# A change to a kernel

A Trainium2 kernel in raw Bass. Each change is traced through the code before it is run; then its result is given, and at the end why.

## The inputs

From the reference program:

~~~python
kernel_name = 'mk_xattn_ffn_d2_seqx_r8_7f0c51'
~~~

The reference program's inputs, by name, type and shape:

~~~text
x: float32 [32, 128, 128]
ctx_1024: float32 [32, 77, 128]
mask_1x1xSxS2_ik0: int32 [1, 1, 128, 77]
L0_xattn_wq: float32 [1024, 128]
L0_xattn_wk: float32 [256, 128]
L0_xattn_wv: float32 [256, 128]
L0_xattn_wo: float32 [128, 1024]
L0_xattn_q_norm_w: float32 [64]
L0_xattn_k_norm_w: float32 [64]
L0_ffn_wg: float32 [8, 128]
L0_ffn_w1: float32 [8, 256, 128]
L0_ffn_w3: float32 [8, 256, 128]
L0_ffn_w2: float32 [8, 128, 256]
L1_xattn_w_q: float32 [128, 128]
L1_xattn_w_k: float32 [128, 128]
L1_xattn_w_v: float32 [128, 128]
L1_xattn_w_o: float32 [128, 128]
L1_ffn_wqkv: float32 [2, 128, 1536]
L1_ffn_q_scale: float32 [2, 64]
L1_ffn_k_scale: float32 [2, 64]
L1_ffn_wo: float32 [2, 512, 128]
L1_ffn_ln_g: float32 [2, 128]
L1_ffn_ln_b: float32 [2, 128]
L1_ffn_w1: float32 [2, 128, 682]
L1_ffn_b1: float32 [2, 682]
L1_ffn_w2: float32 [2, 341, 128]
L1_ffn_b2: float32 [2, 128]
~~~

## The kernel

This version passes the check below. Parts that the changes do not touch are left out, as marked.

~~~python
from contextlib import ExitStack
import numpy as np
import concourse.bass as bass
from concourse import mybir
F32 = mybir.dt.float32
F32R = mybir.dt.float32r
BF16 = mybir.dt.bfloat16
I32 = mybir.dt.int32
U32 = mybir.dt.uint32
ALU = mybir.AluOpType
ACT = mybir.ActivationFunctionType
AX = mybir.AxisListType
NB = 32
T = 128
D = 128
SK = 77
H0, HK0, DH0 = 16, 4, 64
NE, INTER = 8, 256
# ... lines 19 to 22 left out
HID = int(D * 4 * 2 / 3)
HC = [128, 128, HID - 256]
GB = 4
NG = NB // GB
# ... lines 27 to 31 left out
SEG = 2
NBS = NB // SEG
TB = NBS * T // 128
ROOM = NBS * T + 128
NT = TB * 2 + NE
YROWS = NT * 128
ZROWS = (NE * ROOM + 128 + 2047) // 2048 * 2048
class It:
    def __init__(self, i, phase, n, unroll, part):
        self.i, self.phase, self.n, self.unroll, self.part = i, phase, n, unroll, part
        self.static = type(i) is int
    def b(self, lag):
        if self.static and not 0 <= self.i - lag < self.n:
            return None
        return self.i - lag
    def m(self, lag, size):
        return (self.phase - lag) % size
    def seen(self, lag):
        return not self.static or self.i >= lag
    def upto(self, lag, base=0):
        last = min(self.i - lag, self.n - 1) if self.static else self.i - lag
        return last + base + 1
def pipeline(eng, n, lags, unroll, body, parts=None, between=None):
    assert lags % unroll == 0 and (n - lags) % unroll == 0
    ends = (parts or []) + [n]
    for i in range(lags):
        body(It(i, i % unroll, n, unroll, 0))
    for part, end in enumerate(ends):
        first = lags if part == 0 else ends[part - 1]
        assert (end - first) % unroll == 0
        if part > 0 and between is not None:
            between(part - 1)
        with eng.Fori(first, end - unroll + 1, unroll) as r:
            for u in range(unroll):
                body(It(r + u, u, n, unroll, part))
    for i in range(n, n + lags):
        body(It(i, i % unroll, n, unroll, len(ends) - 1))
    if between is not None:
        between(len(ends) - 1)
# ... lines 71 to 74 left out
def count(b, j=1, k=1, base=0):
    return (b + base) * k + j
def program(nc, out, x_in, ctx_in, mask_in, wq0_in, wkv0_in, wo0_in, nrm0_in, wg_in, w1e_in, w3e_in, w2e_in,
            l1_in, wqkv_in, qks_in, wol_in, lng_in, w1l_in, b1l_in, w2l_in,
            ident_in, band_in, rot_in, keyi_in, head_in):
    with ExitStack() as ctx:
# ... lines 81 to 92 left out
        R = [ctx.enter_context(nc.psum_tensor(f"slot{i}", [128, 2, 512], F32)) for i in range(4)]
        def bank(k):
            return R[k // 2][:, k % 2, :]
        X = at("X", [128, NB, D])
# ... lines 97 to 109 left out
        keyi = at("keyi", [128, GB, NE])
        zero = at("zero", [128, 512])
        upper = at("upper", [128, 128], BF16)
        onesb = at("onesb", [128, 128], BF16)
# ... lines 114 to 116 left out
        steps = at("steps", [128, NBS])
        order = at("order", [128, NE, NE])
        tile = at("tile", [128, NT])
        r_ = {}
        r_["xn"] = at("r_xn", [128, 2 * GB, 128])
# ... lines 122 to 126 left out
        r_["M"] = at("r_M", [128, 4, NE], BF16)
        r_["Ms"] = at("r_Ms", [128, SEG, NE], BF16)
        r_["red"] = at("r_red", [128, NE])
        r_["pf"] = at("r_pf", [128, 4, NE])
        r_["t"] = at("r_t", [128, 4, 2, NE])
        r_["pr"] = at("r_pr", [128, NB, 2])
        r_["ps"] = at("r_ps", [128, 2, GB, 2], U32)
        r_["pos"] = at("r_pos", [128, NB, 2], U32)
# ... lines 135 to 138 left out
        h_["gt"] = at("h_gt", [128, NE, NBS])
# ... lines 140 to 142 left out
        h_["ge"] = at("h_ge", [128, NT, NE])
        h_["et"] = at("h_et", [128, NT])
        h_["gn"] = at("h_gn", [128, NT, NE])
        h_["st"] = at("h_st", [128, NT])
        h_["of"] = at("h_of", [128, NT])
        h_["ba"] = at("h_ba", [128, NT])
        table = {}
        h_["dx"] = at("h_dx", [128, SEG, NE])
        h_["eq"] = at("h_eq", [128, 2 * NBS, NE])
        h_["sh"] = at("h_sh", [128, 2 * NBS])
        for n in ("expert", "read"):
            table[n] = at("t_" + n, [128, SEG * NT], I32)
        g_ = {}
        g_["x"] = at("b_x", [128, 4, 128])
# ... lines 157 to 183 left out
        H2 = at("H2", [128, NB, D])
# ... lines 185 to 193 left out
        a["xn"] = at("ac_xn", [128, 2, 128])
# ... lines 195 to 219 left out
        c_ = {}
        c_["yg"] = at("c_yg", [128, 4, 2, 128])
        c_["gi"] = at("c_gi", [128, 4, 2], U32)
        c_["xn"] = at("ac_xn", [128, 2, 128])
        c_["xT"] = at("c_xT", [128, 2, 128])
        c_["c"] = at("c_c", [128, 4, SK])
        c_["qT"] = [at(f"c_qT{p}", [128, 2, 128], F32R) for p in "hl"]
        c_["kh"] = at("c_kh", [128, SK], F32R)
        c_["kl"] = at("c_kl", [128, SK])
        c_["kb"] = [at(f"c_kb{p}", [128, 2, 4, SK], F32R) for p in "hl"]
        c_["vz"] = at("c_vz", [128, 4, 4, 4 * 40])
        c_["nm"] = at("c_nm", [128, 16])
        c_["p"] = at("c_p", [128, 2, 16, SK])
        c_["rcT"] = at("c_rcT", [128, 128])
        c_["pT"] = at("c_pT", [128, 16, 128])
        c_["oT"] = at("c_oT", [128, 2, 128])
        room[0] = weights_end
        Z = at("Z", [128, NB, D])
# ... lines 238 to 241 left out
        both = room[0]
# ... lines 243 to 257 left out
        f["xn"] = at("f_xn", [128, GB, 128])
        f["hn"] = at("f_hn", [128, 2, 512])
        f["hs"] = [at(f"f_h{p}", [128, 2, 512], F32R) for p in "hl"]
        f["gl"] = at("f_gl", [128, 3, 512])
        f["gt"] = at("f_gt", [128, 2, 3, 512])
        f["o"] = at("f_o", [128, 2, 512])
        xs = [nc.dram_tensor(f"routed{h}", (ZROWS, D), F32, kind="Internal").ap() for h in range(SEG)]
        ys = nc.dram_tensor("answers", (SEG * YROWS, D), F32, kind="Internal").ap()
        made = {}
        def S(name):
            if name not in made:
                made[name] = sem(name)
            return made[name]
        def load(e):
            def laid(dst, src, done):
                names = "abcd"[:len(dst.shape) - 1]
                e.dma_start(dst[:].rearrange(f"p {' '.join(names)} -> p ({' '.join(names)})"), src).then_inc(S(done), 16)
            half = NB // 2 * D
            e.dma_start(stage[:, 0, 0:1024], wq0_in).then_inc(S("stage0_in"), 16)
            e.dma_start(stage[:, 1, 0:512], wkv0_in).then_inc(S("stage1_in"), 16)
            e.dma_start(X[:, 0:NB // 2, :], x_in[:, 0:half].rearrange("p (b d) -> p b d", d=D)).then_inc(S("x0_in"), 16)
# ... lines 279 to 281 left out
            e.dma_start(X[:, NB // 2:NB, :], x_in[:, half:2 * half].rearrange("p (b d) -> p b d", d=D)).then_inc(S("x1_in"), 16)
# ... lines 283 to 290 left out
            for h in range(SEG):
                e.dma_start(xs[h].rearrange("(p r) d -> p (r d)", p=128).rearrange("p (r d) -> p r d", d=512), nothing)\
                    .then_inc(S(f"cleared{h}"), 16)
# ... lines 294 to 313 left out
        def split_dve(e):
# ... lines 315 to 324 left out
            e.memset(r_["Ms"][:], 0.0).then_inc(S("r_Ms"), 4)
# ... lines 326 to 348 left out
        def start_pool(e):
            e.wait_ge(S("eps"), 3)
            first_roots(e, 0)
            for t, pattern, partition in ((later[:], [[1, 128]], -1), (expert[:], [[1, NE]], 0), (region[:], [[ROOM, NE]], 0),
                                          (steps[:], [[128, NBS]], 0), (order[:], [[1, NE], [-1, NE]], 0), (tile[:], [[1, NT]], 0)):
                e.iota(t, pattern, base=0, channel_multiplier=partition, allow_small_or_imprecise_dtypes=True).then_inc(S("counted"), 1)
            e.memset(onesb[:], 1.0).then_inc(S("counted"), 1)
            e.wait_ge(S("counted"), 7)
            e.tensor_scalar(upper[:], later[:], 0.0, None, ALU.is_gt).then_inc(S("counted"), 1)
            e.tensor_scalar(order[:], order[:], 0.0, None, ALU.is_ge).then_inc(S("counted"), 1)
        def rows(ap, b):
            return ap[:, bass.ds(b, 1), :]
        def apart(e):
            e.sem_inc(S("apart"), 1)
        def passes(e, o, ws, xs):
            e.matmul(o, ws[1], xs[0], start=True, stop=False)
            e.matmul(o, ws[0], xs[1], start=False, stop=False)
            return e.matmul(o, ws[0], xs[0], start=False, stop=True)
        A_PART = 24
        def a_tensor(e):
# ... lines 369 to 371 left out
            def logits(b):
                e.wait_ge(S("r_v"), count(b, 2, 4))
                e.matmul(R[1][:, 1, 128:128 + NE], r_["xT"][:], wg[:], start=True, stop=True).then_inc(S("r_p"), 1)
            def body(it):
                b = it.b(2)
                if b is not None:
                    if it.seen(4):
                        e.wait_ge(S("ac_oTe"), it.upto(4))
                    if it.static:
                        if it.seen(2):
                            e.wait_ge(S("ac_v"), it.upto(2))
# ... lines 383 to 388 left out
                if b is not None:
                    p = it.m(1, 2)
                    if it.seen(5):
                        e.wait_ge(S("ac_add"), it.upto(5))
                    if it.static:
                        if it.seen(2):
                            e.wait_ge(S("a_ev"), nth(it.upto(2), 3, 3))
                    if it.seen(1):
                        e.wait_ge(S("ac_xl"), it.upto(1))
                    if it.seen(2):
                        e.wait_ge(S("a_kTe"), it.upto(2))
# ... lines 400 to 405 left out
                if b is not None:
                    for half, slot in ((0, 2), (1, 3)):
                        if half == 0:
                            if it.seen(3):
                                e.wait_ge(S("ac_expa"), it.upto(3))
                        else:
                            if it.seen(3):
                                e.wait_ge(S("ac_expb"), it.upto(3))
# ... lines 414 to 419 left out
                if b is not None:
                    if it.seen(2):
                        e.wait_ge(S("a_qTe"), it.upto(2))
                    e.wait_ge(S("ac_cl"), count(b))
                    passes(e, R[1][0:SK, 0, :], [c[:, it.m(1, 4), :] for c in a["c"]], [w[:] for w in wkv0])\
                        .then_inc(S("a_pj"), 1)
                b5 = it.b(5)
                if b5 is not None:
                    if it.seen(2):
                        e.wait_ge(S("a_qTe"), it.upto(2))
                    if it.static and it.seen(4):
# ... lines 431 to 436 stand in the diff
                    e.wait_ge(S("a_kTe"), count(b))
                    for half, slot in ((0, 2), (1, 3)):
                        if half == 0:
                            if it.seen(3):
                                e.wait_ge(S("ac_pTa"), it.upto(3))
                        else:
                            if it.seen(3):
                                e.wait_ge(S("ac_pTb"), it.upto(3))
                        if half == 1 and b5 is not None:
                            logits(b5)
                        for k in range(4):
                            c = 4 * half + k
                            mm = e.matmul(R[slot][:, k // 2, 2 * SK * (k % 2):2 * SK * (k % 2) + 2 * SK],
                                          a["qT"][:, c, :], a["kb"][:, it.m(2, 2), c // 2, :], start=True, stop=True)
                        mm.then_inc(S(("ac_Sa", "ac_Sb")[half]), 1)
# ... lines 452 to 474 stand in the diff
                        if it.seen(2):
                            e.wait_ge(S("a_qTe"), it.upto(2))
                        if it.seen(4):
                            e.wait_ge(S("ac_oTe"), it.upto(4))
# ... lines 479 to 487 left out
                if it.b(0) is not None or it.b(1) is not None:
                    if it.seen(1):
                        e.wait_ge(S("a_ev"), nth(it.upto(1), 3, 3))
                b = it.b(0)
                if b is not None:
                    e.wait_ge(S("ac_xn"), count(b))
                    e.transpose(R[0][:, 1, 384:512], a["xn"][:, it.m(0, 2), :], ident[:]).then_inc(S("ac_xTp"), 1)
# ... lines 495 to 502 left out
                if b is not None:
                    if it.seen(1):
                        e.wait_ge(S("a_ev"), nth(it.upto(1), 3, 3))
                    if it.static:
                        if it.seen(5):
                            e.wait_ge(S("ac_add"), it.upto(5))
                    e.wait_ge(S("ac_oTe"), count(b))
# ... lines 510 to 512 left out
                if it.static and it.i == 3:
                    e.wait_ge(S("late_in"), 16 * N_LATE)
            def totals(h):
                e.wait_ge(S("ac_oTe"), (A_PART - 3 if h == 0 else NB))
                e.wait_ge(S("r_Ms"), 4 + NBS * (h + 1))
                e.matmul(R[1][:, 1, 192:192 + NE], onesb[:], r_["Ms"][:, h, :], start=True, stop=True).then_inc(S("r_n"), 1)
                e.wait_ge(S("r_nr"), h + 1)
            pipeline(e, NB, 8, 8, body, [A_PART], totals)
        def a_scalar(e):
            def body(it):
                b = it.b(2)
                if b is not None:
                    e.wait_ge(S("a_qT"), count(b))
                    e.activation(a["qT"][:].rearrange("p (a c) t -> p a (c t)", a=2), R[1][:], ACT.Copy).then_inc(S("a_qTe"), 1)
# ... lines 527 to 552 left out
                if b is not None:
                    e.wait_ge(S("ac_PV"), count(b))
                    e.activation(a["oT"][:, it.m(3, 2), :, :].rearrange("p (a c) t -> p a (c t)", a=2), R[1][:], ACT.Copy)\
                        .then_inc(S("ac_oTe"), 1)
# ... lines 557 to 560 left out
                if it.static and 2 <= it.i <= 3:
                    split_expert_act(e, it.i - 2)
            pipeline(e, NB, 8, 4, body, [A_PART])
# ... lines 564 to 574 left out
        def layernorm(e, src, dst, b, m):
            return e.tensor_scalar(dst[:, m:m + 1, :], rows(src, b), mv[:, bass.ds(b, 1), 0:1].rearrange("p a b -> p (a b)"),
                                   rs[:, bass.ds(b, 1)], ALU.subtract, ALU.mult)
        def a_vector(e):
# ... lines 579 to 590 left out
            def chosen(b):
                e.wait_ge(S("r_v"), count(b, 4, 4))
                e.tensor_copy(r_["id"][:, bass.ds(b - 3, GB), :], r_["ix"][:, :, 0:2]).then_inc(S("r_g"), 4)
                e.tensor_tensor(r_["dl"][:, bass.ds(b - 3, GB)], r_["mx"][:, :, 1], r_["mx"][:, :, 0], ALU.subtract)\
                    .then_inc(S("r_dl"), 4)
                e.wait_ge(S("r_g"), step(b, 1))
                e.tensor_tensor(r_["oh"][:].rearrange("p a b k -> p (a b) k"),
                                r_["id"][:, bass.ds(b - 3, GB), :].rearrange("p a b -> p (a b)").unsqueeze(2).to_broadcast([128, 2 * GB, NE]),
                                expert[:].unsqueeze(1).to_broadcast([128, 2 * GB, NE]), ALU.is_equal).then_inc(S("r_g"), 4)
                e.wait_ge(S("r_g"), step(b, 2))
                e.tensor_tensor(r_["M"][:], r_["oh"][:, :, 0, :], r_["oh"][:, :, 1, :], ALU.add).then_inc(S("r_M"), 4)
            def places(b, h, p):
                e.wait_ge(S("r_pf"), count(b))
                e.tensor_tensor(r_["pf"][:], R[1][:, 1, 160:192].rearrange("p (a b) -> p a b", b=NE),
                                region[:].unsqueeze(1).to_broadcast([128, GB, NE]), ALU.add).then_inc(S("r_ps"), 4)
                e.tensor_reduce(r_["red"][:], r_["M"][:].rearrange("p a b -> p b a"), AX.X, ALU.add).then_inc(S("r_g"), 4)
                e.wait_ge(S("r_ps"), count(b))
                for k in range(2):
                    i = e.tensor_tensor(r_["t"][:, :, k, :], r_["oh"][:, :, k, :], r_["pf"][:], ALU.mult)
                i.then_inc(S("r_g"), 4)
                e.wait_ge(S("r_g"), step(b, 3))
                e.tensor_tensor(r_["Ms"][:, h, :], r_["Ms"][:, h, :], r_["red"][:], ALU.add).then_inc(S("r_Ms"), 4)
                e.wait_ge(S("r_g"), step(b, 4))
                e.tensor_reduce(r_["pr"][:, bass.ds(b - 3, GB), :], r_["t"][:], AX.X, ALU.add).then_inc(S("r_g"), 16)
                e.wait_ge(S("r_g"), step(b, 8))
                e.tensor_copy(r_["ps"][:, p, :, :], r_["pr"][:, bass.ds(b - 3, GB), :]).then_inc(S("r_at"), 4)
            def tables(h):
                w = h_
                n = slice(NT * h, NT * h + NT)
                e.wait_ge(S("r_n"), h + 1)
                e.tensor_tensor(w["gt"][:], R[1][:, 1, 192:192 + NE].unsqueeze(2).to_broadcast([128, NE, NBS]),
                                steps[:].unsqueeze(1).to_broadcast([128, NE, NBS]), ALU.is_gt).then_inc(S("r_nr"), 1)
# ... lines 623 to 629 left out
                e.tensor_tensor(w["ge"][:], tile[:].unsqueeze(2).to_broadcast([128, NT, NE]),
                                w["cu"][:].unsqueeze(1).to_broadcast([128, NT, NE]), ALU.is_ge).then_inc(S("h_"), 1)
                e.wait_ge(S("h_"), 9 * h + 4)
                e.tensor_reduce(w["et"][:], w["ge"][:], AX.X, ALU.add).then_inc(S("h_"), 1)
                e.tensor_tensor(w["gn"][:], w["ge"][:], w["nt"][:].unsqueeze(1).to_broadcast([128, NT, NE]), ALU.mult).then_inc(S("h_"), 1)
                e.wait_ge(S("h_"), 9 * h + 6)
                e.tensor_reduce(w["st"][:], w["gn"][:], AX.X, ALU.add).then_inc(S("h_"), 1)
                e.tensor_scalar(table["expert"][:, n], w["et"][:], float(NE - 1), None, ALU.min).then_inc(S("r_tab"), 1)
# ... lines 638 to 642 left out
                e.scalar_tensor_tensor(out=w["ba"][:], in0=w["et"][:], scalar=float(ROOM), in1=w["of"][:], op0=ALU.mult, op1=ALU.add)\
                    .then_inc(S("r_tab"), 1)
                e.wait_ge(S("r_tab"), 3 * h + 2)
                e.tensor_scalar(table["read"][:, n], w["ba"][:], float(NE * ROOM), None, ALU.min).then_inc(S("r_tab"), 1)
# ... lines 647 to 650 left out
            def answers(h):
                w = h_
                b = slice(NBS * h, NBS * h + NBS)
                flat2 = lambda t: t[:, b, :].rearrange("p a b -> p (a b)")
                e.wait_ge(S("h_dx"), 2 * h + 2)
                e.tensor_tensor(w["eq"][:], flat2(r_["id"]).unsqueeze(2).to_broadcast([128, 2 * NBS, NE]),
                                expert[:].unsqueeze(1).to_broadcast([128, 2 * NBS, NE]), ALU.is_equal).then_inc(S("r_w"), 1)
                e.wait_ge(S("r_w"), 4 * h + 1)
                e.tensor_tensor(w["eq"][:], w["eq"][:], w["dx"][:, h, :].unsqueeze(1).to_broadcast([128, 2 * NBS, NE]), ALU.mult)\
                    .then_inc(S("r_w"), 1)
                e.wait_ge(S("r_w"), 4 * h + 2)
                e.tensor_reduce(w["sh"][:], w["eq"][:], AX.X, ALU.add).then_inc(S("r_w"), 1)
                e.wait_ge(S("r_w"), 4 * h + 3)
                e.scalar_tensor_tensor(out=flat2(r_["pos"]), in0=w["sh"][:], scalar=float(h * YROWS), in1=flat2(r_["pr"]),
                                       op0=ALU.add, op1=ALU.add).then_inc(S("r_w"), 1)
            def sums(b, half):
                h = slice(8 * half, 8 * half + 8)
                e.wait_ge(S(("ac_expa", "ac_expb")[half]), count(b))
                e.tensor_reduce(a["sum"][:, h], a["p"][:, h, :], AX.X, ALU.add).then_inc(S("a_sum"), 1)
                e.wait_ge(S("a_sum"), count(b, 1 + 2 * half, 4))
                e.reciprocal(a["rc"][:, h], a["sum"][:, h]).then_inc(S("a_sum"), 1)
            def body(it):
                b = it.b(0)
                if b is not None:
                    layernorm(e, X, a["xn"], b, it.m(0, 2)).then_inc(S("ac_xn"), 1)
                b5 = it.b(5)
                if b5 is not None:
                    m = it.m(5, 4)
                    e.wait_ge(S("ac_rs"), count(b5))
                    if past(b5 - 8):
                        e.wait_ge(S(f"r_sc{it.m(5, 8)}"), 4 * (b5 - it.m(5, 8)))
                    apart(e)
                    layernorm(e, X, r_["xn"], b5, it.m(5, 8)).then_inc(S("r_v"), 1)
# ... lines 684 to 688 left out
                if b5 is not None:
                    e.wait_ge(S("r_p"), count(b5, 1, 2))
                    e.tensor_copy(r_["xT"][:], R[1][:, 1, 0:128]).then_inc(S("r_v"), 1)
# ... lines 692 to 694 left out
                if b5 is not None:
                    e.wait_ge(S("r_p"), count(b5, 2, 2))
                    apart(e)
                    e.max(r_["mx"][:, m, :], R[1][:, 1, 128:128 + NE]).then_inc(S("r_v"), 1)
# ... lines 699 to 707 stand in the diff
                    e.tensor_reduce(a["ssk"][0:SK, :], a["sqk"][0:SK, :].rearrange("p (h d) -> p h d", d=DH0),
                                    AX.X, ALU.add).then_inc(S("a_var"), 1)
                    e.wait_ge(S("a_var"), count(b, 1, 4))
# ... lines 711 to 759 left out
                if it.static and it.i < NB // ST:
# ... lines 761 to 766 left out
            pipeline(e, NB, 16, 8, body, [A_PART], tables)
            for h in range(SEG):
                answers(h)
# ... lines 770 to 778 left out
            e.bn_aggr(agg[:, 0, :], st[:, 0, :]).then_inc(ag, 1)
            e.wait_ge(ag, count(b, j + 1, k, base))
            e.tensor_tensor(rows(mv, b), agg[:, 0:1, :], eps[:, 0:1, :], ALU.add).then_inc(vs, 1)
        def root(e, b):
# ... lines 783 to 805 stand in the diff
                b = it.b(1)
                if b is not None:
                    e.wait_ge(S("a_ev"), count(b, 2, 3))
                    if past(b - 1):
# ... lines 810 to 823 left out
                    normalize(e, a, slice(0, 8), SK).then_inc(S("ac_na"), 1)
                b = it.b(1)
                if b is not None:
                    e.wait_ge(S("a_var"), count(b, 4, 4))
# ... lines 828 to 833 stand in the diff
                    root(e, b).then_inc(S("ac_rs"), 1)
                if it.static and it.i < NB // ST - 1:
                    first_roots(e, it.i + 1)
# ... lines 837 to 843 stand in the diff
                e.wait_ge(S("a_pj"), count(it.i - 4, 2, 3))
            e.tensor_copy(t["c"][0][:, m:m + 1, :], rows(ctx_sb, b)).then_inc(S("ac_ch"), 1)
            e.wait_ge(S("ac_ch"), count(b))
            apart(e)
            e.tensor_tensor(t["c"][1][:, m:m + 1, :], rows(ctx_sb, b), t["c"][0][:, m:m + 1, :].bitcast(F32),
                            ALU.subtract).then_inc(S("ac_cl"), 1)
        LAST = SEG * NT - 1
        def b_tensor(e):
# ... lines 852 to 858 left out
            def body(it):
                b = it.b(0)
                if b is not None:
# ... lines 862 to 864 left out
                    e.wait_ge(S(f"b_x{m}"), 4 * (b - m) + 16)
                    e.transpose(bank(m % 2)[:, 0:128], t["x"][:, m, :], ident[:]).then_inc(S("b_T1"), 1)
                b = it.b(1)
                if b is not None:
                    q = it.m(1, 2)
                    if it.m(1, 4) == 0:
                        e.load(expert_of[it.m(1, 8):it.m(1, 8) + 4], table["expert"][0:1, bass.ds(b, 4)])
# ... lines 872 to 875 left out
                    passes(e, bank(2 + q), [x[:, q, :] for x in t["xT"]],
                           [w[:, bass.ds(k, 1), :].rearrange("p a b -> p (a b)") for w in w13]).then_inc(S("b_H"), 1)
# ... lines 878 to 887 left out
                if b is not None:
# ... lines 889 to 893 left out
                    for c in range(2):
                        mm = e.matmul(bank(6 + q)[:, 0:128], t["gT"][:, q, c, :], w2e[:, bass.ds(2 * k + c, 1), :].rearrange("p a b -> p (a b)"),
                                      start=(c == 0), stop=(c == 1))
                    mm.then_inc(S("b_Y"), 1)
            pipeline(e, SEG * NT, 8, 8, body)
        def b_scalar(e):
# ... lines 900 to 920 left out
            pipeline(e, SEG * NT, 4, 4, body)
        def b_vector(e):
            t = g_
            def body(it):
# ... lines 925 to 938 left out
                if b is not None:
                    m = it.m(3, 4)
                    e.wait_ge(S("b_Y"), count(b))
                    if past(b - 4):
                        e.wait_ge(S(f"b_out{m}"), 4 * (b - m))
                    e.tensor_copy(t["y"][:, m, :], bank(6 + m % 2)[:, 0:128]).then_inc(S("b_ye"), 1)
            pipeline(e, SEG * NT, 4, 4, body)
        def b_sync(e):
            t = g_
            def body(it):
                b = it.b(0)
                if b is not None:
                    m = it.m(0, 4)
                    k = e.value_load(table["read"][0:1, bass.ds(b, 1)], min_val=0, max_val=NE * ROOM)
                    if past(b - 4):
                        e.wait_ge(S("b_T1"), count(b - 4))
                    e.dma_start(t["x"][:, m, :], xs[it.part][bass.ds(k, 128), :]).then_inc(S(f"b_x{m}"), 16)
                b = it.b(8)
                if b is not None:
                    m = it.m(8, 4)
                    e.wait_ge(S("b_ye"), count(b))
                    e.dma_start(ys[bass.ds(b * 128, 128), :], t["y"][:, m, :]).then_inc(S(f"b_out{m}"), 16)
            def routed(h):
                if h < SEG:
                    e.wait_ge(S("r_tab"), 3 * h + 3)
                    for j in range(2 * GB):
                        e.wait_ge(S(f"r_sc{j}"), 16 * (NBS // GB) * (h + 1))
            def between(part):
                if part + 1 < SEG:
                    routed(part + 1)
            routed(0)
            pipeline(e, SEG * NT, 8, 4, body, [NT], between)
        d_weights = ((0, slice(0, 1536), wqkv[0], 48), (1, slice(0, 1536), wqkv[1], 48),
                     (0, slice(0, 2 * HID), w1l[0], 64), (0, slice(2 * HID, 4 * HID), w1l[1], 64))
        def split_layers_act(e, n):
            half, cols, (hi, _), value = d_weights[n]
            e.wait_ge(S(f"stage{half}_in"), value)
            e.activation(hi[:], stage[:, half, cols], ACT.Copy).then_inc(S("high"), 1)
# ... lines 977 to 980 left out
        def c_tensor(e):
            t = c_
# ... lines 983 to 985 left out
            def body(it):
                for half, slot in ((0, 2), (1, 3)):
                    b = it.b(5)
                    if b is not None:
                        if half == 0:
                            if it.seen(6):
                                e.wait_ge(S("ac_pTb"), it.upto(6, NB))
                        else:
                            if it.seen(5):
                                e.wait_ge(S("ac_pTa"), it.upto(5, NB))
# ... lines 996 to 1001 left out
                    if b is not None:
                        e.wait_ge(S("c_sp"), count(b, 1, 3))
                        e.wait_ge(S("c_sp"), count(b, 3, 3))
                        if half == 0:
                            if it.seen(5):
                                e.wait_ge(S("ac_expa"), it.upto(5, NB))
                        else:
                            if it.seen(5):
                                e.wait_ge(S("ac_expb"), it.upto(5, NB))
# ... lines 1011 to 1021 left out
                if b is not None:
                    if it.seen(4):
                        e.wait_ge(S("c_sp"), nth(it.upto(4), 3, 3))
# ... lines 1025 to 1030 left out
                if it.b(5) is not None or it.b(2) is not None or it.b(6) is not None:
                    if it.seen(6):
                        e.wait_ge(S("ac_oTe"), it.upto(6, NB))
                    if it.seen(3):
                        e.wait_ge(S("ac_xh"), it.upto(3, NB))
                    if it.seen(7):
                        e.wait_ge(S("ac_add"), it.upto(7, NB))
# ... lines 1038 to 1052 left out
                if b is not None:
                    e.wait_ge(S("ac_xn"), count(b, base=NB))
                    e.transpose(R[0][:, 1, 128:256], t["xn"][:, it.m(2, 2), :], ident[:]).then_inc(S("ac_xTp"), 1)
                b = it.b(6)
                if b is not None:
                    e.wait_ge(S("ac_oTe"), count(b, base=NB))
                    e.matmul(R[0][:, 1, 256:384], t["oT"][:, it.m(6, 2), :], l1[:, 3, :], start=True, stop=True)\
                        .then_inc(S("ac_wo"), 1)
            pipeline(e, NB, 8, 4, body)
        def c_scalar(e):
            t = c_
# ... lines 1064 to 1066 left out
            def body(it):
# ... lines 1068 to 1079 left out
                if b is not None:
                    e.wait_ge(S("c_proj"), count(b))
                    e.activation(t["qT"][0][:, it.m(3, 2), :], R[0][:, 0, 0:128], ACT.Copy, scale=float(DH1) ** -0.5)
# ... lines 1083 to 1090 left out
                if it.static and 0 <= it.i <= 3:
                    split_layers_act(e, it.i)
            pipeline(e, NB, 8, 4, body)
        def c_vector(e):
            t = c_
# ... lines 1096 to 1103 left out
            def body(it):
                b = it.b(2)
                if b is not None:
                    e.wait_ge(S("c_rs"), count(b))
                    layernorm(e, X, t["xn"], b, it.m(2, 2)).then_inc(S("ac_xn"), 1)
# ... lines 1109 to 1113 left out
                if b is not None:
                    m = it.m(1, 4)
                    e.wait_ge(S(f"r_sc{m}"), 8 * (b - m) + 32 + 4 * NB)
                    for k in range(2):
                        if k == 1:
                            e.wait_ge(S("c_mix"), count(b, 1, 2))
                        e.scalar_tensor_tensor(out=rows(X, b), in0=t["yg"][:, m, k:k + 1, :], scalar=r_["w"][:, k, bass.ds(b, 1)],
# ... lines 1121 to 1130 left out
                if b is not None:
                    e.wait_ge(S("ac_v"), count(b, base=NB))
                    e.scalar_tensor_tensor(out=t["qT"][1][:, it.m(3, 2), :], in0=R[0][:, 0, 0:128], scalar=float(DH1) ** -0.5,
# ... lines 1134 to 1150 left out
                if b3 is not None:
# ... lines 1152 to 1154 left out
                    e.tensor_tensor(t["oT"][:, it.m(5, 2), :], R[0][:, 1, 0:128], t["rcT"][:], ALU.mult).then_inc(S("ac_oTe"), 1)
# ... lines 1156 to 1165 left out
                if it.static and 0 <= it.i <= 3:
                    split_layers_dve(e, it.i)
                if it.static and it.i in (1, 2):
                    l = it.i - 1
                    e.tensor_tensor(T1[:, l, :, :], rot[:, 0, :, :], qks[:, l, 0, :, :], ALU.mult).then_inc(S("d_con"), 1)
                    e.tensor_tensor(T2[:, l, :, :], rot[:, 1, :, :], qks[:, l, 1, :, :], ALU.mult).then_inc(S("d_con"), 1)
            pipeline(e, NB, 8, 4, body)
# ... lines 1173 to 1179 stand in the diff
                    m = it.m(0, 4)
                    if past(b - 4):
                        e.wait_ge(S("c_mix"), count(b - 4, 2, 2))
                    apart(e)
                    e.tensor_copy(c_["gi"][:, m, :], r_["pos"][:, bass.ds(b, 1), :].rearrange("p a b -> p (a b)")).then_inc(S("c_gi"), 1)
                    e.wait_ge(S("c_gi"), count(b))
                    apart(e)
                    for k in range(2):
                        e.indirect_dma_start(c_["yg"][:, m, k, :], None, ys[:, :],
                                             bass.IndirectOffsetOnAxis(ap=c_["gi"][:, m, k:k + 1], axis=0)).then_inc(S(f"r_sc{m}"), 16)
                b = it.b(1)
                if b is not None:
                    e.wait_ge(S("c_st"), count(b, 3, 3))
                    root(e, b).then_inc(S("c_rs"), 1)
                b = it.b(2)
                if b is not None:
# ... lines 1196 to 1198 left out
                    apart(e)
                    e.tensor_copy(c_["c"][:, m:m + 1, :], rows(ctx_sb, b)).then_inc(S("ac_ch"), 1)
                b = it.b(6)
# ... lines 1202 to 1208 stand in the diff
            e.dma_start(stage[:, 1, 0:1536], wqkv_in[:, 1536:3072]).then_inc(S("stage1_in"), 16)
            e.wait_ge(S("split"), 5)
            e.dma_start(stage[:, 0, 0:4 * HID], w1l_in).then_inc(S("stage0_in"), 16)
# ... lines 1212 to 1223 left out
        def da_tensor(e, l):
# ... lines 1225 to 1228 left out
            def body(it):
                b = it.b(2)
                if b is not None:
# ... lines 1232 to 1236 left out
                    if it.seen(4):
                        e.wait_ge(S("d_max"), nth(it.upto(4, B), 2, 2))
# ... lines 1239 to 1242 left out
                    if it.seen(2):
                        e.wait_ge(S("d_hl"), it.upto(2, B))
                    if it.seen(6):
                        e.wait_ge(S("d_add"), it.upto(6, B))
                    passes(e, R[1][:, 0, :], x, [w[:, 1024:1536] for w in wqkv[l]]).then_inc(S("d_vp"), 1)
                b = it.b(3)
                if b is not None:
                    if it.seen(4):
                        e.wait_ge(S("d_exp"), it.upto(4, B))
# ... lines 1252 to 1257 left out
                if b is not None:
                    if it.seen(5):
                        e.wait_ge(S("d_div"), nth(it.upto(5, B), 2, 2))
# ... lines 1261 to 1265 left out
                if b is not None:
                    if it.seen(6):
                        e.wait_ge(S("d_oTe"), it.upto(6, B))
# ... lines 1269 to 1282 left out
                if it.b(5) is not None or it.b(1) is not None:
                    if it.seen(2):
                        e.wait_ge(S("d_v"), it.upto(2, B))
                    if it.static:
                        if it.seen(2):
                            e.wait_ge(S("d_hl"), it.upto(2, B))
                        if it.seen(6):
                            e.wait_ge(S("d_add"), it.upto(6, B))
# ... lines 1291 to 1307 left out
            pipeline(e, NB, 8, 4, body)
        def da_scalar(e, l):
# ... lines 1310 to 1347 left out
            pipeline(e, NB, 8, 4, body)
        def da_vector(e, l):
            t, B = d, NB * l
            da_start(e, l)
            def body(it):
# ... lines 1353 to 1362 left out
                if b is not None and l == 0:
                    e.tensor_scalar(rows(Z, b), rows(X, b), mv[:, bass.ds(b, 1), 0:1].rearrange("p a b -> p (a b)"),
                                    rs[:, bass.ds(b, 1)], ALU.subtract, ALU.mult).then_inc(S("d_zn"), 1)
# ... lines 1366 to 1386 left out
                if b is not None:
                    e.wait_ge(S("d_S"), count(b, base=B))
                    if it.seen(2):
                        e.wait_ge(S("d_rot"), nth(it.upto(2, B), 3, 3))
# ... lines 1391 to 1395 left out
                b6 = it.b(6)
                if b6 is not None:
                    m = it.m(6, 4)
                    e.wait_ge(S(f"d_h2_{m}"), 8 * (b6 + B) + 32 - 8 * m)
                    apart(e)
                    e.bn_stats(st[:, 0, :], rows(H2, b6)).then_inc(S("ac_bn"), 1)
# ... lines 1402 to 1407 left out
                b5 = it.b(5)
                if b5 is not None:
                    e.wait_ge(S("d_wo"), count(b5, base=B))
                    e.tensor_tensor(rows(Z, b5), rows(Z, b5), R[1][:, 0:1, 0:128], ALU.add).then_inc(S("d_add"), 1)
                if b6 is not None:
                    stats_tail(e, b6, S("ac_bn"), S("ac_ag"), S("ac_ve"), base=B + 2 * NB)
            pipeline(e, NB, 8, 4, body)
        def da_pool(e, l):
# ... lines 1416 to 1435 left out
            pipeline(e, NB, 8, 4, body)
        def da_sync(e, l):
# ... lines 1438 to 1442 left out
            def body(it):
                b = it.b(0)
                if b is not None:
# ... lines 1446 to 1449 left out
                    if it.seen(4):
                        e.wait_ge(S("d_zT"), it.upto(4, B))
                        apart(e)
                    e.dma_start(d["z"][:, m:m + 1, 0:64], Z[:, bass.ds(b, 1), 0:64]).then_inc(S(f"d_z_{m}"), 16)
                    e.dma_start(d["z"][1:128, m:m + 1, 64:128], Z[0:127, bass.ds(b, 1), 64:128]).then_inc(S(f"d_z_{m}"), 16)
                b = it.b(5)
                if b is not None:
                    s = S(f"d_h2_{it.m(5, 4)}")
                    e.wait_ge(S("d_add"), count(b, base=B))
                    e.dma_start(H2[:, bass.ds(b, 1), 0:64], Z[:, bass.ds(b, 1), 0:64]).then_inc(s, 16)
                    e.dma_start(H2[1:128, bass.ds(b, 1), 64:128], Z[0:127, bass.ds(b, 1), 64:128]).then_inc(s, 16)
            pipeline(e, NB, 8, 4, body)
# ... lines 1462 to 1464 left out
        def df_tensor(e, l):
# ... lines 1466 to 1469 left out
            def body(it):
                for c, n in enumerate(HC):
# ... lines 1472 to 1482 left out
                    if b is not None and c == 0:
# ... lines 1484 to 1486 left out
                        for j in range(GB):
# ... lines 1488 to 1494 left out
                    if b is not None and c == 0:
# ... lines 1496 to 1498 left out
                        for j in range(GB):
                            mm = e.transpose(R[0][:, 0, 128 * j:128 * j + 128], t["xn"][:, j, :], ident[:])
                        mm.then_inc(S("f_xT"), 1)
            pipeline(e, NG, 4, 2, body)
        def df_scalar(e, l):
# ... lines 1504 to 1518 left out
            pipeline(e, NG, 4, 2, body)
        def df_vector(e, l):
# ... lines 1521 to 1524 left out
            def body(it):
                for c, n in enumerate(HC):
# ... lines 1527 to 1534 left out
                    if b is not None and c == 0:
                        for j in range(GB):
                            bj = b * GB + j
                            i = e.tensor_scalar(t["xn"][:, j:j + 1, :], rows(H2, bj),
                                                mv[:, bass.ds(bj, 1), 0:1].rearrange("p a b -> p (a b)"), rs[:, bass.ds(bj, 1)],
# ... lines 1540 to 1542 left out
                    if b is not None and c == 0:
                        zr = Z[:, bass.ds(b * GB, GB), :]
                        e.wait_ge(S("f_y"), count(b, base=B))
                        e.tensor_tensor(zr, zr, R[0][:, 1, :].rearrange("p (a b) -> p a b", b=128), ALU.add).then_inc(S("f_add"), 1)
                        if l == DEPTH - 1:
                            m = it.m(2, 2)
                            e.wait_ge(S("f_add"), count(b, base=B))
                            if not (it.static and it.i < 4):
                                e.wait_ge(S(f"out{m}"), 8 * (b - m))
                            e.tensor_tensor(t["o"][:, m, :].rearrange("p (a b) -> p a b", b=128), zr, X[:, bass.ds(b * GB, GB), :],
# ... lines 1553 to 1565 left out
            pipeline(e, NG, 4, 2, body)
        def df_sync(e):
            def body(it):
                b = it.b(2)
                if b is not None:
                    m = it.m(2, 2)
                    e.wait_ge(S("f_o"), count(b))
                    e.dma_start(out[:, bass.ds(b * 512, 512)], f["o"][:, m, :]).then_inc(S(f"out{m}"), 16)
            pipeline(e, NG, 4, 2, body)
# ... lines 1575 to 1619 left out
def lay_out(i):
    x = i["x"]
    a = {}
    a["x"] = x.transpose(1, 0, 2).reshape(T, NB * D)
    a["ctx"] = i["ctx_1024"].transpose(2, 0, 1).reshape(D, NB * SK)
    a["mask"] = i["mask_1x1xSxS2_ik0"].reshape(T, SK)
    a["wq0"] = i["L0_xattn_wq"].T
    a["wkv0"] = np.concatenate([i["L0_xattn_wk"].T, i["L0_xattn_wv"].T], axis=1)
    a["wo0"] = i["L0_xattn_wo"].T.reshape(8, 128, D).transpose(1, 0, 2).reshape(128, 8 * D)
    a["nrm0"] = np.stack([np.tile(i["L0_xattn_q_norm_w"], 2), np.tile(i["L0_xattn_k_norm_w"], 2)], axis=1)
    a["wg"] = i["L0_ffn_wg"].T
    a["w1e"] = i["L0_ffn_w1"].reshape(NE * INTER, D).T
    a["w3e"] = i["L0_ffn_w3"].reshape(NE * INTER, D).T
    a["w2e"] = i["L0_ffn_w2"].transpose(0, 2, 1).reshape(NCH, 128, D).transpose(1, 0, 2).reshape(128, NCH * D)
    a["l1"] = np.concatenate([i["L1_xattn_w_" + n].T for n in "qkvo"], axis=1)
    a["wqkv"] = i["L1_ffn_wqkv"].transpose(1, 0, 2).reshape(D, DEPTH * 1536)
    qk = np.stack([i["L1_ffn_q_scale"], i["L1_ffn_k_scale"]], axis=1)
    swapped = np.concatenate([qk[..., DL // 2:], qk[..., :DL // 2]], axis=-1)
    a["qks"] = np.tile(np.stack([qk, swapped], axis=1).reshape(1, -1), (T, 1))
# ... lines 1639 to 1661 left out
    both = lambda x, y: np.concatenate([x, y], axis=-1)
# ... lines 1663 to 1682 left out
~~~

## The check

Each version is built for the chip and then run in the instruction-level simulator with its race detector on. The run must end, and the outputs must be finite and agree with the reference within bounds. A version can fail by a data race, a semaphore race, a deadlock, NaN or inf, wrong values, a read of memory that it has not written, or a refusal by the build. The simulator fills memory that was never written with NaN and refuses most reads of bytes that still belong to an earlier tile.

## Change 1, to the kernel above

~~~diff
--- before.py
+++ after.py
@@ -431,6 +431,19 @@
                         e.wait_ge(S("ac_oTe"), it.upto(4))
                     e.wait_ge(S("r_v"), count(b5, 1, 4))
                     e.transpose(R[1][:, 1, 0:128], r_["xn"][:, it.m(5, 8), :], ident[:]).then_inc(S("r_p"), 1)
+                b6 = it.b(6)
+                if b6 is not None and it.m(6, GB) == 3:
+                    if b5 is None:
+                        e.wait_ge(S("ac_oTe"), NB)
+                    e.wait_ge(S("r_M"), count(b6))
+                    e.wait_ge(S("r_Ms"), count(b6))
+                    e.matmul(R[1][:, 1, 160:192], upper[:], r_["M"][:].rearrange("p a b -> p (a b)"), start=True, stop=False)
+                    for j in range(GB):
+                        for k in range(j):
+                            e.matmul(R[1][:, 1, 160 + NE * j:168 + NE * j], onesb[:], r_["M"][:, k, :], start=False, stop=False)
+                        mm = e.matmul(R[1][:, 1, 160 + NE * j:168 + NE * j], onesb[:], r_["Ms"][:, half_of(it, 6), :],
+                                      start=False, stop=(j == GB - 1))
+                    mm.then_inc(S("r_pf"), 4)
                 b = it.b(2)
                 if b is not None:
                     e.wait_ge(S("a_qTe"), count(b))
@@ -452,23 +465,12 @@
                 if b5 is not None:
                     if b is None:
                         logits(b5)
-                    if it.m(5, 4) == 3:
-                        e.wait_ge(S("r_M"), count(b5))
-                        e.wait_ge(S("r_Ms"), count(b5))
-                        e.wait_ge(S("r_v"), count(b5, 4, 4))
-                        e.matmul(R[1][:, 1, 160:192], upper[:], r_["M"][:].rearrange("p a b -> p (a b)"), start=True, stop=False)
-                        for j in range(GB):
-                            for k in range(j):
-                                e.matmul(R[1][:, 1, 160 + NE * j:168 + NE * j], onesb[:], r_["M"][:, k, :], start=False, stop=False)
-                            mm = e.matmul(R[1][:, 1, 160 + NE * j:168 + NE * j], onesb[:], r_["Ms"][:, it.part, :],
-                                          start=False, stop=(j == GB - 1))
-                        mm.then_inc(S("r_pf"), 4)
                 b = it.b(3)
                 if b is not None:
                     if b5 is not None:
                         e.wait_ge(S("r_v"), count(b5, 4, 4))
-                        if it.m(5, 4) == 3:
-                            e.wait_ge(S("r_ps"), count(b5))
+                    if b6 is not None and it.m(6, GB) == 3:
+                        e.wait_ge(S("r_ps"), count(b6))
                     if it.seen(1):
                         e.wait_ge(S("ac_v"), it.upto(1))
                     if it.static:
@@ -699,9 +701,11 @@
                     e.wait_ge(S("r_v"), count(b5, 3, 4))
                     apart(e)
                     e.max_index(r_["ix"][:, m, :], r_["mx"][:, m, :], R[1][:, 1, 128:128 + NE]).then_inc(S("r_v"), 1)
-                    if m == 3:
-                        chosen(b5)
-                        places(b5, it.part, it.m(8, 8) // GB)
+                b6 = it.b(6)
+                if b6 is not None and it.m(6, GB) == 3:
+                    places(b6, half_of(it, 6), it.m(9, 8) // GB)
+                if b5 is not None and m == 3:
+                    chosen(b5)
                 b = it.b(1)
                 if b is not None:
                     e.wait_ge(S("a_k"), count(b, 1, 3))
@@ -783,23 +787,25 @@
             apart(e)
             return e.tensor_tensor(rs[:, bass.ds(b, 1)], mv[:, bass.ds(b, 1), 1:2].rearrange("p a b -> p (a b)"),
                                    nhalf[:, 0:1], ALU.pow)
-        def scatter(e, it, j, lag):
-            b = it.b(lag)
+        def half_of(it, lag):
+            if it.static:
+                return (it.i - lag) // NBS
+            return (A_PART + it.phase - lag) // NBS if it.part else 0
+        def scatter(e, it):
+            b = it.b(9)
             if b is not None:
+                j = it.m(9, GB)
                 e.wait_ge(S("r_at"), b + (GB - j))
                 apart(e)
                 for k in range(2):
-                    e.indirect_dma_start(xs[it.part][:, :], bass.IndirectOffsetOnAxis(ap=r_["ps"][:, it.m(lag, 8) // GB, j, k:k + 1], axis=0),
-                                         r_["xn"][:, it.m(lag, 8), :], None).then_inc(S(f"r_sc{it.m(lag, 8)}"), 16)
+                    e.indirect_dma_start(xs[half_of(it, 9)][:, :],
+                                         bass.IndirectOffsetOnAxis(ap=r_["ps"][:, it.m(9, 8) // GB, j, k:k + 1], axis=0),
+                                         r_["xn"][:, it.m(9, 8), :], None).then_inc(S(f"r_sc{it.m(9, 8)}"), 16)
         def a_pool(e):
             e.wait_ge(S("ctx_in"), 16)
             def body(it):
                 if it.static and it.i == 7:
                     e.wait_ge(S("cleared0"), 16)
-                if it.phase % 4 > 0:
-                    scatter(e, it, it.phase % 4 - 1, 9)
-                if it.phase % 4 == 3:
-                    scatter(e, it, 3, 8)
                 b = it.b(0)
                 if b is not None:
                     split_context(e, a, it, b)
@@ -828,6 +834,7 @@
                     if past(b - 2):
                         e.wait_ge(S("ac_expb"), count(b - 2))
                     e.tensor_tensor(a["rq"][:, it.m(1, 2), :], a["vvq"][:], nhalf[:, 0:16], ALU.pow).then_inc(S("a_rq"), 1)
+                scatter(e, it)
                 b = it.b(4)
                 if b is not None:
                     e.wait_ge(S("ac_ve"), count(b))
@@ -837,7 +844,7 @@
             def cleared(h):
                 if h == 0:
                     e.wait_ge(S("cleared1"), 16)
-            pipeline(e, NB, 8, 8, body, [A_PART], cleared)
+            pipeline(e, NB, 16, 8, body, [A_PART], cleared)
         def split_context(e, t, it, b):
             m = it.m(0, 4)
             if past(it.i - 4):
@@ -1173,7 +1180,11 @@
         def c_pool(e):
             e.wait_ge(S("r_w"), 8)
             for m in range(4):
-                e.wait_ge(S(f"b_out{m}"), 16 * SEG * NT // 4)
+                e.wait_ge(S(f"b_out{m}"), 16 * NT // 4)
+            def second_half(part):
+                if part == 0:
+                    for m in range(4):
+                        e.wait_ge(S(f"b_out{m}"), 16 * SEG * NT // 4)
             def body(it):
                 b = it.b(0)
                 if b is not None:
@@ -1202,7 +1213,7 @@
                 if b is not None:
                     e.wait_ge(S("ac_ve"), count(b, base=NB))
                     root(e, b).then_inc(S("ac_rs"), 1)
-            pipeline(e, NB, 8, 4, body)
+            pipeline(e, NB, 8, 4, body, [NBS], second_half)
         def load_d(e):
             e.wait_ge(S("b_Y"), LAST + 1)
             e.dma_start(stage[:, 0, 0:1536], wqkv_in[:, 0:1536]).then_inc(S("stage0_in"), 16)
~~~

### Trace

1. The diff, hunk by hunk.
 - PE hunk 1: the `r_pf` prefix matmuls move from the `b5` group to `b6 = it.b(6)`, after the `b5` transpose and before the scores. They write `R[1][:, 1, 160:192]` and read `upper`, `onesb`, `r_["M"]`, `r_["Ms"]`; waits are `r_M`, `r_Ms`, and `ac_oTe` when `b5` is None.
 - PE hunk 2: the old block goes, with its `r_v` wait; the `r_ps` wait now counts `b6`.
 - Vector hunk: `places` runs for `b6` and `chosen` stays on `b5`; the `ps` slot becomes `it.m(9, 8) // GB`.
 - Pool hunks: `half_of` is new; every scatter is at lag 9, after `a_rq`; `a_pool` takes 16 lags instead of 8.
 - `c_pool`: starts after half of `b_out`, waiting for the rest between blocks 15 and 16.

2. Group trips on PE. `it.m(6, 4) == 3` holds at i = 9, 13, 17, 21, giving b6 = 3, 7, 11, 15. Part 1 has i = 25 and 29, giving 19 and 23; the tail has 33 and 37, giving 27 and 31. `half_of(it, 6)` returns 0 in part 0; in part 1 it is (24 + phase - 6) // 16 = 1 for phases 0 to 7; in the tail (33 - 6) // 16 = 1. Static i = 6, 7 give b6 = 0, 1, not group ends. The PE prologue of 8 keeps the register b6 at 2 or more. The halves are right.

3. Semaphore counts for the group. At i = 9, `r_M` needs 4, which `chosen(3)` gives at vector i = 8. `r_Ms` needs 4, the memset. For b6 = 7 it needs 8: memset plus `places(3)`. For 19 it needs 20 = 4 + 4·4. `totals(0)` also needs 20, after the group at i = 21, before i = 24. `chosen` and `places` still alternate per group, so the `r_g` steps keep their order. `chosen(7)` at i = 12 rewrites `M` only after `places(3)` waited for `r_pf`, so the PE reads of `M` are finished. These counts close.

4. Scatter. b = i - 9 and j = b % 4; the wait is b + 4 - j, so b = 0 to 3 all wait for 4. The `ps` slot is (b % 8) // 4; `places(3)` at i = 9 writes (9 - 9) % 8 // 4 = 0, and `places(7)` at i = 13 writes 1. `half_of(it, 9)` in part 1 is (15 + phase) // 16: 0 at phase 0 (b = 15), then 1 (b = 16 onward). With 16 static trips, the first register b is 7; the tail reaches i = 47 and b = 31 goes at i = 40. `cleared1` is waited after i = 23, before b = 16 at i = 25.

5. Slot reuse. Does `ps` slot 0 get rewritten under a scatter? `places(11)` runs at vector i = 17. At i = 13 to 16 the vector engine waited on `r_sc0` to `r_sc3` reaching 32, both copies of blocks 0 to 3. The `xn` slots carry the same wait `4 * (b5 - it.m(5, 8))`. No overlap there.

6. Deadlock. Pool at i = 9 waits for `r_at` 4 after emitting `a_rq`. The vector engine produces it in `places`, which needs `r_pf` from PE at i = 9, which needs `r_M` from vector i = 8. The PE block stands before anything that needs `places`; PE's later `r_ps` wait follows its own `r_pf`. No cycle in the printed lines.

7. PE hunk 1 again, by bank. `R[1][:, 1, :]` is one 2 KiB bank: the transpose result lies in columns 0:128, logits in 128:136, prefix in 160:192, all on 128 partitions. At i = 9, b5 = 4, PE issues `e.transpose(R[1][:, 1, 0:128], ...)` with `r_p`. The vector engine then runs `e.wait_ge(S("r_p"), count(b5, 1, 2))` and `e.tensor_copy(r_["xT"][:], R[1][:, 1, 0:128])`, giving `r_v` step 2. What stops PE from writing that bank during this copy?

8. After the transpose, PE meets `r_M` at 4 and `r_Ms` at 4. `chosen(3)` raised the first in vector iteration 8, before the layernorm of b5 = 4 that the transpose itself waited for; the second is the memset. Both hold already. The static `ac_oTe` wait applies only when `b5 is None`. So the upper-triangle matmul and ten small ones into columns 160:192 follow at once, with nothing tied to the `xT` copy. The wait that would order it, `r_v` count(b, 2, 4), stands in `logits`, later in PE's stream.

9. Does the old placement have this? There the block followed `logits` and waited for `r_v` at count(b5, 4, 4), after the copy, `max` and `max_index`; the bank was quiet. The new block has lost that wait, and its `r_M` belongs to the previous block, so it implies nothing about the copy of b5.

10. Are disjoint columns enough? The Trainium skill's page on PSUM says TensorE writing while VectorE reads the same bank and 32-partition quadrant is a collision, even at disjoint columns, with no arbitration; it asks for guarding by bank and quadrant. Both accesses span all four quadrants. This recurs at i = 9, 13, ..., 33; only i = 37 escapes, as b5 is None. The unordered pair stands.

11. The other readers of that bank. `places` reads 160:192 after `max_index`; the next PE writes at lag 3 wait for `r_v` step 4 and for `r_ps` of b6. The `start=True` of `logits` clears only bits, and the prefix group is already closed. Those close.

12. `c_pool`. NT = 16·2 + 8 = 40, so the first wait is 160 per slot, tiles 0 to 39. Tiles 36 to 39 leave at sync i = 44 to 47, after `routed(1)` at i = 40, so new `r_sc` increments cannot meet that wait. Blocks 0 to 15 gather rows below YROWS = 5120, while sync writes rows from 5120; block 16 follows `second_half`. The operand is the whole `ys[:, :]`, but `r_["pos"]` carries `h * YROWS`, so real rows are disjoint. Overlays of `c_yg` cannot be formed, the allocation lines being left out.

13. Weighing. Indices, halves and counts agree. The one fault found is the prefix matmul writing bank 1 of `R[1]` while the vector engine may still copy the transpose from it, met first at i = 9 on unordered instructions. The early gather from `ys` is a lesser risk of the same class. The forecast is a data race of the PSUM bank kind.

Verdict before the run: it fails with a data race (chance of passing: 27 in 100).

### Result

The version failed with a data race.

~~~text
PsumBankConflict: PSUM bank conflict (core 0): DVE READ(slot1) and the earlier PE WRITE(slot1) both use PSUM bank 3, partitions 0-31, and nothing orders them: the earlier instruction is PE instruction #462 and engine DVE is only synchronized with PE instructions through #451.
Prior Instruction I-10972 :  PE Matmult out=[dt.float32@slot1_set+696:[[1024, 128], [1, 8]]] in=[dt.bfloat16@r_Ms_80_set:[[16, 128], [1, 8]], dt.bfloat16@onesb_66_set:[[128, 128], [1, 128]]] start_tensor_calc=False stop_tensor_calc=True tile_size=(128, 128) tile_position=(0, 0)  update:S[r_pf]+=4
Current Instruction I-3703 : DVE TensorCopy wait:S[r_p]>=9 out=[dt.float32@r_xT_74_set:[[128, 128], [1, 128]]] in=[dt.float32@slot1_set+512:[[1024, 128], [1, 128]]]  update:S[r_v]++1
~~~

## Trying a fix

Steps 7 to 10 found it: DVE's `r_p>=9` covers PE through #451, the `b5` = 4 transpose, while prefix matmul #462 already writes bank 3. The repair needs `r_v` step 2 before the prefix; between score halves it adds no earlier blocking wait.

~~~diff
--- before.py
+++ after.py
@@ -433,7 +433,9 @@
                     e.transpose(R[1][:, 1, 0:128], r_["xn"][:, it.m(5, 8), :], ident[:]).then_inc(S("r_p"), 1)
                 b6 = it.b(6)
-                if b6 is not None and it.m(6, GB) == 3:
+                def prefix():
                     if b5 is None:
                         e.wait_ge(S("ac_oTe"), NB)
+                    else:
+                        e.wait_ge(S("r_v"), count(b5, 2, 4))
                     e.wait_ge(S("r_M"), count(b6))
                     e.wait_ge(S("r_Ms"), count(b6))
@@ -457,4 +459,6 @@
                                 e.wait_ge(S("ac_pTb"), it.upto(3))
                         if half == 1 and b5 is not None:
+                            if b6 is not None and it.m(6, GB) == 3:
+                                prefix()
                             logits(b5)
                         for k in range(4):
@@ -466,4 +470,6 @@
                     if b is None:
                         logits(b5)
+                elif b6 is not None and it.m(6, GB) == 3:
+                    prefix()
                 b = it.b(3)
                 if b is not None:
~~~

The copy ends before the prefix, and `max` waits for the later `logits` matmul, so both DVE reads are ordered against it. Seven groups use the half-loop call; i = 37 uses the `elif`. The wait already stood there in `logits`, so no new cycle is expected. The larger risk is the early gather: its operand is all of `ys`, and left-out overlays may meet the second half of the expert phase. That keeps the odds near even. Chance of passing: 56 in 100.

The patched version passed the check.

The run confirms that the patched kernel is ordered where the check looks; it was not run on a chip. The patch cures the fault with the wait `logits` already needed. It gives up part of the move: the prefix group now follows the first half of the scores. The `elif` call for i = 37 and the `ac_oTe` wait there were not tested alone, nor was the left-out code around them. The early gather stayed in and drew no report.

## Why change 1 failed

A TensorE write and a VectorE read in one PSUM bank and quadrant collide even at disjoint columns; the message and the Trainium skill's PSUM page give this rule. Before the change, `e.wait_ge(S("r_v"), count(b5, 4, 4))` in front of the group held it until that block's reads ended. A chip would be harmed whenever the two overlap in time: error 1004 and mostly wrong data for the reader.

The trace in hindsight. The forecast was right. Steps 7 to 10 decided it, and they hold: 462 − 451 = 11 matches "upper-triangle matmul and ten small ones". Steps 3 and 5 lean on `step` and `past`, whose definitions are left out, and step 11 on left-out lag-3 lines. The first run stopped at trip 9, before the early gather of step 12. The patched version keeps that gather and passes, so the check finds no fault in it; step 13's "lesser risk" did not come about there.

To carry over. When TensorE work is moved within an instruction stream, list the waits left behind and check, for each write, every other engine's read or write in the same PSUM bank and quadrant, even at disjoint columns; a semaphore that TensorE raises before the moved write does not order that write before the accesses of an engine that waits for it.
